# Transformer decoder layer with self-attention, cross-attention and quantised feed-forward

A Trainium2 kernel in raw Bass, and a series of changes to it. Each change is traced through the code, then its result is given.

Three functions, `self_attention`, `cross_attention` and `feed_forward`, each open a block of their own in which SP issues the loads and stores, PE transposes and multiplies, and ACT, DVE and (where printed) Pool do the elementwise work. `self_attention` takes `GB` = 4 samples per group and keeps one `y` for the whole group, stored under the semaphore `stored`. The other two take sample after sample through four slots, with `x_in[:, b, :]`, `y[:, b, :]`, `loaded[b]` and `stored[b]` for slot b. Inside each block, all ordering between engines comes from explicit semaphores: `y_ready` lets SP store a finished `y`, and the counts in `stored` and `loaded` tell DVE when it may write `y` and read `x_in` again. At the end of each block SP waits for its stores.

## The inputs

The reference program's inputs, by name, type and shape:

~~~text
x: float32 [64, 128, 256]
ctx_1024: float32 [64, 128, 256]
L0_attn_Wq: float32 [256, 1024]
L0_attn_Wkv: float32 [256, 2048]
L0_attn_Wo: float32 [1024, 256]
L0_attn_bo: float32 [256]
L0_xattn_Wq: float32 [256, 256]
L0_xattn_Wk: float32 [256, 256]
L0_xattn_Wv: float32 [256, 256]
L0_xattn_Wo: float32 [256, 256]
L0_xattn_q_norm_w: float32 [16]
L0_xattn_k_norm_w: float32 [16]
L0_ffn_w_gate: float32 [704, 256]
L0_ffn_w_up: float32 [704, 256]
L0_ffn_w_down: float32 [256, 704]
~~~

## The kernel

This version passes the check below. Parts that the changes do not touch are left out, as marked.

~~~python
from contextlib import ExitStack
import numpy as np
import concourse.bass as bass
from concourse import mybir
ALU = mybir.AluOpType
ACT = mybir.ActivationFunctionType
AX = mybir.AxisListType
F32 = mybir.dt.float32
F32R = mybir.dt.float32r
I32 = mybir.dt.int32
P = 128
GB = 4
LN_EPS = 1e-5
RMS_EPS = 1e-6
def f32(ap):
    return ap.bitcast(F32)
def every_group(eng, groups, body):
    body(0, True, groups == 1)
    if groups > 2:
        with eng.Fori(1, groups - 1) as g:
            body(g, False, False)
    if groups > 1:
        body(groups - 1, False, True)
# ... lines 24 to 28 left out
    def __init__(self, eng, sem, per, waited=None):
        self.eng, self.sem, self.per, self.n, self.waited = eng, sem, per, 0, waited
    def group(self, g):
        assert self.n in (0, self.per), self.n
        self.g, self.n = g, 0
# ... lines 34 to 37 left out
RSQRT_LINKS = 2 + 3 * 3
# ... lines 39 to 45 left out
NORM_LINKS = 1 + 3 + RSQRT_LINKS
def layernorm_stats(nc, link, y, ln, eps):
    for b in range(GB):
        last = nc.vector.bn_stats(ln["stats"][:, b, :], y[:, b, :])
    link(last)
    link.eng.sem_inc(link.waited, 1)
    for b in range(GB):
        last = nc.vector.bn_aggr(ln["mv"][:, b, :], ln["stats"][:, b, :])
# ... lines 54 to 61 left out
def norm_tiles(sb, tag):
    return {"stats": sb(f"{tag}_stats", [P, GB, 6]), "mv": sb(f"{tag}_mv", [P, GB, 2]),
            "var": sb(f"{tag}_var", [P, GB]), "rstd": sb(f"{tag}_rstd", [P, GB]), "tmp": sb(f"{tag}_tmp", [P, GB])}
def self_attention(nc, x_dram, wq_dram, wkv_dram, wo_dram, bo_dram, ident_dram, out_dram):
    B, S, D = x_dram.shape
    inner = wq_dram.shape[1]
    HD = 64
    SCALE = float(HD) ** -0.5
    KC = D // P
    PAIRS = inner // P
    HEADS = inner // HD
    G = B // GB
    T = GB * S
    VC = HD + 1
# ... lines 76 to 78 left out
    with ExitStack() as ctx:
        def sb(name, shape, dt=F32):
            return ctx.enter_context(nc.sbuf_tensor("a_" + name, shape, dt))
        def bank(name):
            return ctx.enter_context(nc.psum_tensor("a_" + name, [P, 512], F32))
        def sem(name):
            return ctx.enter_context(nc.semaphore("a_" + name))
# ... lines 86 to 89 left out
        ident = sb("ident", [P, P])
        x_in = sb("x_in", [P, GB, D])
        x_res = sb("x_res", [P, GB, D])
        xt_hi, xt_lo = sb("xt_hi", [P, KC, T], F32R), sb("xt_lo", [P, KC, T], F32R)
        qt, kt = sb("qt", [P, 2, T]), sb("kt", [P, 2, T])
# ... lines 95 to 107 left out
        pv_bank = [o_bank, k_bank]
        x_in_loaded, x_res_loaded, stored = sem("x_in_loaded"), sem("x_res_loaded"), sem("stored")
        w_loaded = [sem("w_loaded0"), sem("w_loaded1")]
        const_loaded = sem("const_loaded")
# ... lines 112 to 118 left out
        xt_hi_ready, q_ready, ot_hi_ready, v_ready = sem("xt_hi_ready"), sem("q_ready"), sem("ot_hi_ready"), sem("v_ready")
        probs_ready = [sem("probs_ready0"), sem("probs_ready1")]
        xt_lo_ready, k_ready, ot_lo_ready = sem("xt_lo_ready"), sem("k_ready"), sem("ot_lo_ready")
        max_ready = sem("max_ready")
        shifted = [sem("shifted0"), sem("shifted1")]
        pt_ready = [sem("pt_ready0"), sem("pt_ready1")]
        recip_ready = sem("recip_ready")
        o_ready = [sem("o_ready0"), sem("o_ready1")]
        y_added, y_ready, ln_link, stats_waited = sem("y_added"), sem("y_ready"), sem("ln_link"), sem("stats_waited")
        def columns(t, i):
            return t[:, :, i * inner:(i + 1) * inner]
        def staged(i):
            return stage[:, i % 2, :].rearrange("p (c n) -> p c n", c=PAIRS if i == 3 else KC)
        weights = [
            (wq_dram.rearrange("(c p) n -> p c n", p=P), columns(w_hi, 0), columns(w_lo, 0)),
            (wkv_dram[:, 0:inner].rearrange("(c p) n -> p c n", p=P), columns(w_hi, 1), columns(w_lo, 1)),
            (wkv_dram[:, inner:2 * inner].rearrange("(c p) n -> p c n", p=P), columns(w_hi, 2), columns(w_lo, 2)),
            (wo_dram.rearrange("(c p) n -> p c n", p=P), wo_hi[:, :, :], wo_lo[:, :, :]),
        ]
        block = ctx.enter_context(nc.Block())
        @block.sync
        def _(sp):
            sp.dma_start(x_in[:, :, :], x_g[0]).then_inc(x_in_loaded, 16)
            sp.dma_start(ident[:, :], ident_dram).then_inc(const_loaded, 16)
            sp.dma_start(bo[:, :], bo_dram.rearrange("(o n) -> o n", o=1).broadcast_to([P, D])).then_inc(const_loaded, 16)
            for i, (src, _, _) in enumerate(weights):
                if i >= 2:
                    sp.wait_ge(w_lo_ready, i - 1)
                sp.dma_start(staged(i), src).then_inc(w_loaded[i % 2], 16)
            def group(g, first, last):
                if not first:
                    sp.wait_ge(y_added, 2 * g)
                sp.dma_start(x_res[:, :, :], x_g[g]).then_inc(x_res_loaded, 16)
                if not last:
                    sp.wait_ge(xt_done, 2 * g + 2)
                    sp.dma_start(x_in[:, :, :], x_g[g + 1]).then_inc(x_in_loaded, 16)
                if not first:
                    sp.wait_ge(y_ready, g)
                    sp.dma_start(out_g[g - 1], y[:, :, :]).then_inc(stored, 16)
            every_group(sp, G, group)
            sp.wait_ge(y_ready, G)
            sp.dma_start(out_g[G - 1], y[:, :, :]).then_inc(stored, 16)
            sp.wait_ge(stored, 16 * G)
        @block.tensor
        def _(pe):
            def transpose_x(g, c, dst):
                for b in range(GB):
                    last = nc.tensor.transpose(dst[:, b * P:(b + 1) * P], x_in[:, b, c * P:(c + 1) * P], ident[:, :])
                last.then_inc(xt_done, 1)
            def xt(c, cols=slice(0, T)):
                return xt_hi[:, c, cols], xt_lo[:, c, cols]
            def w(c, at, n):
                return w_hi[:, c, at:at + n], w_lo[:, c, at:at + n]
            def project_q(p):
                for c in range(KC):
                    last = split_matmuls(nc, q_bank[:, 0:T], w(c, p * P, P), xt(c), c == 0, c == KC - 1)
                last.then_inc(q_done, 1)
            def project_k(p):
                for c in range(KC):
                    last = split_matmuls(nc, k_bank[:, 0:T], w(c, inner + p * P, P), xt(c), c == 0, c == KC - 1)
                last.then_inc(k_done, 1)
            def project_v(job):
                for i in range(2):
                    b = job % 2 * 2 + i
                    for c in range(KC):
# ... lines 184 to 284 left out
        def _(act):
            def split_x(g, c, src):
                act.wait_ge(xt_done, 2 * g + c + 1)
                nc.scalar.activation(xt_hi[:, c, :], src[:, 0:T], ACT.Copy).then_inc(xt_hi_ready, 1)
            def keep_q(k, p):
                act.wait_ge(q_done, k + 1)
                nc.scalar.activation(qt[:, p % 2, :], q_bank[:, 0:T], ACT.Copy).then_inc(q_ready, 1)
            def keep_v(g, job):
                act.wait_ge(v_done, g * 8 + job + 1)
                b, h = job % 2 * 2, job // 2 * 4
                for i in range(2):
                    last = nc.scalar.activation(v[:, b + i, h:h + 4, 0:HD],
                                                f_bank[:, i * 256:(i + 1) * 256].rearrange("p (h d) -> p h d", h=4), ACT.Copy)
                last.then_inc(v_ready, 1)
            def split_o(k, p):
                act.wait_ge(ot_done, k)
                nc.scalar.activation(ot_hi[:, (p - 1) % PAIRS, :], f_bank[:, 0:T], ACT.Copy).then_inc(ot_hi_ready, 1)
            def group(g, first, last_group):
                for p in range(PAIRS):
                    k = g * PAIRS + p
                    if not (first and p == 0):
                        split_o(k, p)
                    if p < 7 or not last_group:
                        keep_q(k + 1, p + 1)
                    for s in range(2):
                        act.wait_ge(shifted[s], k + 1)
                        nc.scalar.activation(probs[:, s, :, :], probs[:, s, :, :], ACT.Exp, scale=SCALE).then_inc(probs_ready[s], 1)
                    if p < 6:
                        keep_v(g, p + 2)
                    elif p == 7 and not last_group:
                        keep_v(g + 1, 0)
                    if p == 6 and not last_group:
                        split_x(g + 1, 0, f_bank)
                        split_x(g + 1, 1, o_bank)
                    act.wait_ge(t_done[0], k + 1)
                    nc.scalar.activation(pt[:, 0, :, :], t_bank[0][:, :].rearrange("p (b q) -> p b q", b=GB),
                                         ACT.Copy).then_inc(pt_ready[0], 1)
                    if p == 7 and not last_group:
                        keep_v(g + 1, 1)
            split_x(0, 0, f_bank)
            split_x(0, 1, o_bank)
            for i, (_, hi, _) in enumerate(weights):
                act.wait_ge(w_loaded[i % 2], 16 * (i // 2 + 1))
                nc.scalar.activation(hi, staged(i), ACT.Copy).then_inc(w_hi_ready, 1)
                if i == 2:
                    keep_q(0, 0)
                    keep_v(0, 0)
                    keep_v(0, 1)
            every_group(act, G, group)
            split_o(G * PAIRS, PAIRS)
        @block.vector
        def _(dve):
            link = Links(dve, ln_link, NORM_LINKS, stats_waited)
            def split_x(g, c, src):
                dve.wait_ge(xt_hi_ready, 2 * g + c + 1)
                nc.vector.tensor_tensor(xt_lo[:, c, :], src[:, 0:T], f32(xt_hi[:, c, :]), ALU.subtract).then_inc(xt_lo_ready, 1)
            def keep_k(k, p):
                dve.wait_ge(k_done, k + 1)
                nc.vector.tensor_copy(kt[:, p % 2, :], k_bank[:, 0:T]).then_inc(k_ready, 1)
            def split_o(k, p):
                dve.wait_ge(ot_hi_ready, k)
                at = (p - 1) % PAIRS
                nc.vector.tensor_tensor(ot_lo[:, at, :], f_bank[:, 0:T], f32(ot_hi[:, at, :]), ALU.subtract).then_inc(ot_lo_ready, 1)
            def add_residual(g):
                dve.wait_ge(x_res_loaded, 16 * (g + 1))
                dve.wait_ge(stored, 16 * g)
                for half, src in ((0, o_bank), (1, f_bank)):
                    dve.wait_ge(wo_done, 2 * g + half + 1)
                    rows = slice(2 * half, 2 * half + 2)
                    nc.vector.tensor_tensor(y[:, rows, :], src[:, 0:2 * D].rearrange("p (b d) -> p b d", b=2),
                                            x_res[:, rows, :], ALU.add).then_inc(y_added, 1)
            def finish_norm(g):
                link.group(g)
                dve.wait_ge(y_added, 2 * g + 2)
                link(nc.vector.tensor_tensor(y[:, :, :], y[:, :, :], bo[:, :].unsqueeze(1).to_broadcast([P, GB, D]), ALU.add))
                layernorm_stats(nc, link, y, ln, LN_EPS)
                layernorm_apply(nc, y, ln).then_inc(y_ready, 1)
            def group(g, first, last_group):
                for p in range(PAIRS):
                    k = g * PAIRS + p
                    dve.wait_ge(s_done, k + 1)
                    for s in range(2):
                        sc = s_bank[s][:, :].rearrange("p (b n) -> p b n", b=GB)
                        nc.vector.reduce_max(mx[:, s, :], sc, AX.X).then_inc(max_ready, 1)
                        dve.wait_ge(max_ready, 2 * k + s + 1)
                        nc.vector.tensor_tensor(probs[:, s, :, :], sc, mx[:, s, :].unsqueeze(2).to_broadcast([P, GB, P]),
                                                ALU.subtract).then_inc(shifted[s], 1)
                    if not (first and p == 0):
# ... lines 373 to 404 left out
def cross_attention(nc, x_dram, ctx_dram, wqt_dram, wkt_dram, wvt_dram, wot_dram, q_norm_dram, k_norm_dram,
                    rope_dram, ident_dram, out_dram):
    B, S, D = x_dram.shape
    HD = 16
    HEADS = D // HD
    SCALE = float(HD) ** -0.5
    KC = D // P
    G = B // GB
    VC = HD + 1
    NV = 4
    assert S == P and D == 2 * P and HEADS == 16
    with ExitStack() as ctx:
        def sb(name, shape, dt=F32):
            return ctx.enter_context(nc.sbuf_tensor("c_" + name, shape, dt))
        def bank(name):
            return ctx.enter_context(nc.psum_tensor("c_" + name, [P, 512], F32))
        def sem(name):
            return ctx.enter_context(nc.semaphore("c_" + name))
        stage = sb("stage", [P, 4, KC, D])
        wq_hi, wq_lo = sb("wq_hi", [P, KC, D], F32R), sb("wq_lo", [P, KC, D], F32R)
        wkv_hi, wkv_lo = sb("wkv_hi", [P, KC, 2 * D], F32R), sb("wkv_lo", [P, KC, 2 * D], F32R)
        wo_hi, wo_lo = sb("wo_hi", [P, KC, D], F32R), sb("wo_lo", [P, KC, D], F32R)
        ident = sb("ident", [P, P])
        rope = sb("rope", [P, 2, 2, HD])
        norm_w = sb("norm_w", [P, 2, 2, HD])
        rope_w = sb("rope_w", [P, 2, 2, HD])
        consts = sb("consts", [P, 3, 2 * HEADS])
        x_in, ctx_in = sb("x_in", [P, GB, D]), sb("ctx_in", [P, GB, D])
        xt_hi, xt_lo = sb("xt_hi", [P, 2, KC, P], F32R), sb("xt_lo", [P, 2, KC, P], F32R)
        qk_raw, qk_sq = sb("qk_raw", [P, 2, HEADS, HD]), sb("qk_sq", [P, 2, HEADS, HD])
        qk_cos, qk_sin = sb("qk_cos", [P, 2, HEADS, HD]), sb("qk_sin", [P, 2, HEADS, HD])
        ms, rms, rms_h, rms_t = (sb(name, [P, 2 * HEADS]) for name in ("ms", "rms", "rms_h", "rms_t"))
        q_mask = sb("q_mask", [P, NV * (D + HD)])
        k_rot = sb("k_rot", [P, D])
        qt, kt = sb("qt", [P, KC, NV, P]), sb("kt", [P, KC, P])
        v = sb("v", [P, 2, HEADS, VC])
        probs = sb("probs", [P, 2, NV, P])
        pt = sb("pt", [P, KC, 2, NV, P])
        mx = sb("mx", [P, 2, NV])
        rsum = sb("rsum", [P, HEADS])
        o_norm = sb("o_norm", [P, D])
        ot_hi, ot_lo = sb("ot_hi", [P, KC, P], F32R), sb("ot_lo", [P, KC, P], F32R)
        y = sb("y", [P, GB, D])
        stats, mv = sb("stats", [P, 6]), sb("mv", [P, 2])
        var, rstd, var_h, var_t = (sb(name, [P, 1]) for name in ("var", "rstd", "var_h", "var_t"))
        s_bank = [bank("s_bank0"), bank("s_bank1")]
        t_bank = [bank("t_bank0"), bank("t_bank1")]
        m_bank = [bank(f"m_bank{i}") for i in range(4)]
        loaded, stored = [sem(f"loaded{b}") for b in range(GB)], [sem(f"stored{b}") for b in range(GB)]
        w_loaded, const_loaded, rope_loaded = sem("w_loaded"), sem("const_loaded"), sem("rope_loaded")
        w_hi_ready, w_lo_ready = sem("w_hi_ready"), sem("w_lo_ready")
        consts_ready, consts_filled, rope_ready = sem("consts_ready"), sem("consts_filled"), sem("rope_ready")
        xt_done, qkv_done, qk_done = sem("xt_done"), sem("qkv_done"), sem("qk_done")
        s_done = sem("s_done")
        t_done = [sem("t_done0"), sem("t_done1")]
        pv_done, ot_done, wo_done = sem("pv_done"), sem("ot_done"), sem("wo_done")
        xt_hi_ready, qkv_kept, qk_ready, ot_hi_ready = sem("xt_hi_ready"), sem("qkv_kept"), sem("qk_ready"), sem("ot_hi_ready")
        probs_ready = [sem("probs_ready0"), sem("probs_ready1")]
        pt_ready = [sem("pt_ready0"), sem("pt_ready1")]
        xt_lo_ready, ms_ready, ot_lo_ready = sem("xt_lo_ready"), sem("ms_ready"), sem("ot_lo_ready")
        max_ready, shifted = sem("max_ready"), [sem("shifted0"), sem("shifted1")]
        recip_ready, o_ready = sem("recip_ready"), sem("o_ready")
        y_added, stats_ready, var_ready, y_ready = sem("y_added"), sem("stats_ready"), sem("var_ready"), sem("y_ready")
        stats_waited = sem("stats_waited")
        sum_ready, mv_ready = sem("sum_ready"), sem("mv_ready")
        rotated, rstd_ready = sem("rotated"), sem("rstd_ready")
        rms_link, var_link = sem("rms_link"), sem("var_link")
        weights = [(wqt_dram, wq_hi[:, :, :], wq_lo[:, :, :]), (wkt_dram, wkv_hi[:, :, 0:D], wkv_lo[:, :, 0:D]),
                   (wvt_dram, wkv_hi[:, :, D:2 * D], wkv_lo[:, :, D:2 * D]), (wot_dram, wo_hi[:, :, :], wo_lo[:, :, :])]
        block = ctx.enter_context(nc.Block())
        @block.sync
        def _(sp):
            def load(n, b):
                sp.dma_start(x_in[:, b, :], x_dram[n]).then_inc(loaded[b], 16)
                sp.dma_start(ctx_in[:, b, :], ctx_dram[n]).then_inc(loaded[b], 16)
            sp.dma_start(ident[:, :], ident_dram).then_inc(const_loaded, 16)
            load(0, 0)
            for i, (src, _, _) in enumerate(weights):
                sp.dma_start(stage[:, i, :, :], src.rearrange("(c p) n -> p c n", p=P)).then_inc(w_loaded, 16)
            sp.dma_start(rope[:, :, :, :], rope_dram).then_inc(rope_loaded, 16)
            for i, w in enumerate((q_norm_dram, k_norm_dram)):
                row = w.rearrange("(o n) -> o n", o=1)
                sp.dma_start(norm_w[:, 0, i, :], row.broadcast_to([P, HD])).then_inc(rope_loaded, 16)
                for half in range(2):
                    to, at = half * HD // 2, (1 - half) * HD // 2
                    sp.dma_start(norm_w[:, 1, i, to:to + HD // 2],
                                 row[:, at:at + HD // 2].broadcast_to([P, HD // 2])).then_inc(rope_loaded, 16)
            for b in range(1, GB):
                load(b, b)
            def group(g, first, last):
                for b in range(GB):
                    n = g * GB + b
                    if not (first and b == 0):
                        sp.wait_ge(y_ready, n)
                        prev = (b - 1) % GB
                        sp.dma_start(out_dram[n - 1], y[:, prev, :]).then_inc(stored[prev], 16)
                        if b == 0 or not last:
                            load(n + 3, prev)
            every_group(sp, G, group)
            sp.wait_ge(y_ready, B)
            sp.dma_start(out_dram[B - 1], y[:, GB - 1, :]).then_inc(stored[GB - 1], 16)
            for b in range(GB):
                sp.wait_ge(stored[b], 16 * G)
        @block.tensor
        def _(pe):
            def transpose_in(n, b, g):
                pe.wait_ge(loaded[b], 32 * (g + 1))
                for i, src in enumerate((x_in, ctx_in)):
                    for c in range(KC):
                        at = (i * KC + c) * P
                        last = nc.tensor.transpose(m_bank[2][:, at:at + P], src[:, b, c * P:(c + 1) * P], ident[:, :])
                last.then_inc(xt_done, 1)
            def project(n):
                pe.wait_ge(xt_lo_ready, n + 1)
                for i, (dst, hi, lo) in enumerate(((m_bank[0][:, 0:D], wq_hi, wq_lo), (m_bank[1][:, 0:2 * D], wkv_hi, wkv_lo))):
                    for c in range(KC):
                        last = split_matmuls(nc, dst, (xt_hi[:, i, c, :], xt_lo[:, i, c, :]), (hi[:, c, :], lo[:, c, :]),
                                             c == 0, c == KC - 1)
                last.then_inc(qkv_done, 1)
            def transpose_qk(n):
                pe.wait_ge(rotated, n + 1)
                pe.wait_ge(qkv_kept, n + 1)
                for c in range(KC):
                    for w in range(NV):
                        nc.tensor.transpose(m_bank[c][:, w * P:(w + 1) * P],
# ... lines 530 to 659 left out
        def _(dve):
            def split_in(n):
                dve.wait_ge(xt_hi_ready, n + 1)
                nc.vector.tensor_tensor(xt_lo[:, :, :, :].rearrange("p i c t -> p (i c t)"), m_bank[2][:, :],
                                        f32(xt_hi[:, :, :, :]).rearrange("p i c t -> p (i c t)"), ALU.subtract).then_inc(xt_lo_ready, 1)
            def sum_squares(n):
                dve.wait_ge(qkv_kept, n + 1)
                nc.vector.reduce_sum(ms[:, :], qk_sq[:, :, :, :].rearrange("p i h d -> p (i h) d"), AX.X).then_inc(sum_ready, 1)
                dve.wait_ge(sum_ready, n + 1)
                nc.vector.tensor_scalar(ms[:, :], ms[:, :], 1.0 / HD, RMS_EPS, ALU.mult, ALU.add).then_inc(ms_ready, 1)
            def shift(n, c):
                dve.wait_ge(s_done, 2 * n + c + 1)
                for s in range(2):
                    sc = s_bank[s][:, :].rearrange("p (w k) -> p w k", w=NV)
                    nc.vector.reduce_max(mx[:, s, :], sc, AX.X).then_inc(max_ready, 1)
                    dve.wait_ge(max_ready, 4 * n + 2 * c + s + 1)
                    nc.vector.tensor_tensor(probs[:, s, :, :], sc, mx[:, s, :].unsqueeze(2).to_broadcast([P, NV, P]),
                                            ALU.subtract).then_inc(shifted[s], 1)
            def split_o(n):
                dve.wait_ge(ot_hi_ready, n + 1)
                nc.vector.tensor_tensor(ot_lo[:, :, :].rearrange("p c t -> p (c t)"), m_bank[3][:, 0:D],
                                        f32(ot_hi[:, :, :]).rearrange("p c t -> p (c t)"), ALU.subtract).then_inc(ot_lo_ready, 1)
            def add_residual(n, b, g):
                dve.wait_ge(wo_done, n + 1)
                dve.wait_ge(loaded[b], 32 * (g + 1))
                dve.wait_ge(stored[b], 16 * g)
                nc.vector.tensor_tensor(y[:, b, :], m_bank[3][:, 0:D], x_in[:, b, :], ALU.add).then_inc(y_added, 1)
                dve.wait_ge(y_added, n + 1)
                nc.vector.bn_stats(stats[:, :], y[:, b, :]).then_inc(stats_ready, 1)
                dve.wait_ge(stats_ready, n + 1)
                dve.sem_inc(stats_waited, 1)
                nc.vector.bn_aggr(mv[:, :], stats[:, :]).then_inc(mv_ready, 1)
                dve.wait_ge(mv_ready, n + 1)
                nc.vector.tensor_scalar(var[:, :], mv[:, 1:2], LN_EPS, None, ALU.add).then_inc(var_ready, 1)
            def apply_norm(n, b):
                dve.wait_ge(rstd_ready, n + 1)
                nc.vector.tensor_scalar(y[:, b, :], y[:, b, :], mv[:, 0:1], rstd[:, 0:1],
                                        ALU.subtract, ALU.mult).then_inc(y_ready, 1)
            def normalise_o(n):
                dve.wait_ge(pv_done, n + 1)
                pv = m_bank[3][:, 0:HEADS * VC].rearrange("p (h c) -> p h c", h=HEADS)
                nc.vector.reciprocal(rsum[:, :], pv[:, :, HD]).then_inc(recip_ready, 1)
                dve.wait_ge(recip_ready, n + 1)
                nc.vector.tensor_tensor(o_norm[:, :].rearrange("p (h d) -> p h d", h=HEADS), pv[:, :, 0:HD],
                                        rsum[:, :].unsqueeze(2).to_broadcast([P, HEADS, HD]), ALU.mult).then_inc(o_ready, 1)
            def group(g, first, last_group):
                for b in range(GB):
                    n = g * GB + b
# ... lines 708 to 733 left out
        def _(pool):
            RMS_LINKS, VAR_LINKS = 7, 4
            def after(sem, value, ins):
                ins.then_inc(sem, 1)
                pool.wait_ge(sem, value)
# ... lines 739 to 793 left out
BLOCK = 16
QUANT_LINKS = 8
def quantise(nc, link, t, src, blocks, per_block=BLOCK):
    s, rs, s_hi, s_lo = (t[k][:, 0:blocks] for k in ("s", "rs", "s_hi", "s_lo"))
    v, m, q = (t[k][:, 0:blocks * per_block] for k in ("v", "m", "q"))
    link(nc.vector.tensor_reduce(s, src, AX.X, ALU.max, apply_absolute_value=True))
    link(nc.vector.tensor_scalar(s, s, 1.0 / 6.0, 1e-12, ALU.mult, ALU.max))
    nc.vector.reciprocal(rs, s)
    link(nc.vector.tensor_scalar(s_hi.bitcast(I32), s.bitcast(I32), -(1 << 14), None, ALU.bitwise_and))
    nc.vector.tensor_scalar(rs, rs, 1.0 - 2.0 ** -23, None, ALU.mult)
    link(nc.vector.tensor_tensor(s_lo, s, s_hi, ALU.subtract))
    link(nc.vector.tensor_tensor(v.rearrange("p (n k) -> p n k", k=per_block), src,
                                 rs.unsqueeze(2).to_broadcast([P, blocks, per_block]), ALU.mult))
    link(nc.vector.tensor_scalar(m.bitcast(I32), v.bitcast(I32), 0x7F800000, None, ALU.bitwise_and))
    link(nc.vector.tensor_scalar(m, m, 1.0, 1.5 * 2.0 ** 22, ALU.max, ALU.mult))
    link(nc.vector.tensor_tensor(v, v, m, ALU.add))
    return nc.vector.tensor_tensor(q, v, m, ALU.subtract)
# ... lines 811 to 816 left out
def feed_forward(nc, x_dram, gate_dram, up_dram, down_dram, ident_dram, out_dram):
    B, S, D = x_dram.shape
    F = gate_dram.shape[0]
    G = B // GB
    KC = D // P
    HALF = F // 2
    FC = -(-F // P)
    TAIL = F - (FC - 1) * P
    WT = 2 * F // P
    XB, HB = D // BLOCK, F // BLOCK
    assert S == P and 2 * F == WT * P and TAIL == 64 and HALF <= 512
    with ExitStack() as ctx:
        def sb(name, shape, dt=F32):
            return ctx.enter_context(nc.sbuf_tensor("f_" + name, shape, dt))
        def bank(name, n=1):
            return ctx.enter_context(nc.psum_tensor("f_" + name, [P, n, 512], F32))
        def sem(name):
            return ctx.enter_context(nc.semaphore("f_" + name))
        def quant_tiles(tag, blocks):
            shapes = {"s": blocks, "rs": blocks, "s_hi": blocks, "s_lo": blocks, "v": blocks * BLOCK, "m": blocks * BLOCK, "q": blocks * BLOCK}
            return {k: sb(f"{tag}_{k}", [P, n]) for k, n in shapes.items()}
# ... lines 838 to 843 left out
        qw = quant_tiles("qw", XB * 4)
        x_in = sb("x_in", [P, GB, D])
        xq = sb("xq", [P, 2, D])
        xt = sb("xt", [P, 2, KC, P], F32R)
# ... lines 848 to 856 left out
        w_banks = [g_bank, u_bank]
        loaded, stored = [sem(f"loaded{b}") for b in range(GB)], [sem(f"stored{b}") for b in range(GB)]
        const_loaded, gu_loaded, down_loaded, consts_filled = sem("const_loaded"), sem("gu_loaded"), sem("down_loaded"), sem("consts_filled")
        wq_ready, w_rescaled, wt_done, wt_kept = sem("wq_ready"), sem("w_rescaled"), sem("wt_done"), sem("wt_kept")
# ... lines 861 to 866 left out
        xq_ready, hq_ready, rstd_ready, var_link = sem("xq_ready"), sem("hq_ready"), sem("rstd_ready"), sem("var_link")
        mv_ready = sem("mv_ready")
        W_COLS = 4 * D
        gu_pieces = [(a, min(W_COLS, WT * D - a)) for a in range(0, WT * D, W_COLS)]
        down_pieces = [(a, F) for a in range(0, KC * F, F)]
        pieces = gu_pieces + down_pieces
        def gu_blocks():
            for i in range(2):
                for c in range(KC):
                    for t in range(WT):
                        yield i, t * D + c * P, wgu[:, i, c, t * P:(t + 1) * P], P
        def down_blocks():
            for i in range(2):
                for c in range(FC):
                    for t in range(KC):
                        rows = TAIL if c == FC - 1 else P
                        yield i, t * F + c * P, wd[0:rows, i, c, t * P:(t + 1) * P], rows
        w_blocks = [list(gu_blocks()), list(down_blocks())]
        W_BATCH = 4
        block = ctx.enter_context(nc.Block())
        @block.sync
        def _(sp):
            whole = F // P * P
            full = F // P
            tiles = w_src[:, :].rearrange("p (t k) -> p t k", k=D)
            sp.dma_start(tiles[:, 0:full, :], gate_dram[0:whole].rearrange("(t p) k -> p t k", p=P)).then_inc(gu_loaded, 16)
            sp.dma_start(tiles[0:TAIL, full, :], gate_dram[whole:F]).then_inc(gu_loaded, 16)
            sp.dma_start(tiles[TAIL:P, full, :], up_dram[0:P - TAIL]).then_inc(gu_loaded, 16)
            sp.dma_start(tiles[:, full + 1:WT, :], up_dram[P - TAIL:F].rearrange("(t p) k -> p t k", p=P)).then_inc(gu_loaded, 16)
            sp.dma_start(ident[:, :], ident_dram).then_inc(const_loaded, 16)
            for b in range(GB):
                sp.dma_start(x_in[:, b, :], x_dram[b]).then_inc(loaded[b], 16)
            sp.wait_ge(wq_ready, len(gu_pieces))
            sp.dma_start(w_src[:, 0:KC * F].rearrange("p (t k) -> p t k", k=F),
                         down_dram.rearrange("(t p) k -> p t k", p=P)).then_inc(down_loaded, 16)
            def group(g, first, last):
                for b in range(GB):
                    n = g * GB + b
                    if not (first and b == 0):
                        sp.wait_ge(y_ready, n)
                        prev = (b - 1) % GB
                        sp.dma_start(out_dram[n - 1], y[:, prev, :]).then_inc(stored[prev], 16)
                        if b == 0 or not last:
                            sp.dma_start(x_in[:, prev, :], x_dram[n + 3]).then_inc(loaded[prev], 16)
            every_group(sp, G, group)
            sp.wait_ge(y_ready, B)
            sp.dma_start(out_dram[B - 1], y[:, GB - 1, :]).then_inc(stored[GB - 1], 16)
            for b in range(GB):
                sp.wait_ge(stored[b], 16 * G)
        @block.tensor
        def _(pe):
            def transpose_x(n):
                pe.wait_ge(xq_ready, n + 1)
                for i in range(2):
                    for c in range(KC):
                        at = (i * KC + c) * P
                        last = nc.tensor.transpose(x_bank[:, 0, at:at + P], xq[:, i, c * P:(c + 1) * P], ident[:, :])
                last.then_inc(xt_done, 1)
            def gate_up(n):
                pe.wait_ge(xt_ready, n + 1)
                for i, dst in enumerate((g_bank, u_bank)):
                    for j in range(2):
                        at = (2 * i + j) * HALF
                        for c in range(KC):
                            last = split_matmuls(nc, dst[:, j, 0:HALF], (xt[:, 0, c, :], xt[:, 1, c, :]),
                                                 (wgu[:, 0, c, at:at + HALF], wgu[:, 1, c, at:at + HALF]), c == 0, c == KC - 1)
                last.then_inc(gu_done, 1)
            def transpose_h(n):
                pe.wait_ge(hq_ready, n + 1)
                order = [(i, c) for i in range(2) for c in range(FC - 1)] + [(0, FC - 1), (1, FC - 1)]
                for at, (i, c) in enumerate(order):
# ... lines 938 to 987 left out
        def _(act):
            def keep_xt(n):
                act.wait_ge(xt_done, n + 1)
                nc.scalar.activation(xt[:, :, :, :].rearrange("p i c t -> p (i c t)"), x_bank[:, 0, :], ACT.Copy).then_inc(xt_ready, 1)
            def keep_ht(n):
                act.wait_ge(ht_done, n + 1)
                whole = 2 * (FC - 1)
                flat, src = ht[:, :, :].rearrange("p c t -> p (c t)"), h_bank[:, :, :].rearrange("p b n -> p (b n)")
                nc.scalar.activation(flat[:, 0:whole * P], src[:, 0:whole * P], ACT.Copy)
                nc.scalar.activation(flat[0:TAIL, whole * P:], src[0:TAIL, whole * P:2 * FC * P], ACT.Copy).then_inc(ht_ready, 1)
            batch = 0
            for which in w_blocks:
                for k in range(0, len(which), W_BATCH):
                    act.wait_ge(wt_done, batch + 1)
                    for j, (_, _, dst, rows) in enumerate(which[k:k + W_BATCH]):
                        last = nc.scalar.activation(dst, w_banks[batch % 2][0:rows, 0, j * P:(j + 1) * P], ACT.Copy)
                    last.then_inc(wt_kept, 1)
                    batch += 1
            keep_xt(0)
            def group(g, first, last_group):
                for b in range(GB):
                    n = g * GB + b
                    act.wait_ge(gu_done, n + 1)
                    nc.scalar.activation(silu[:, :].rearrange("p (j k) -> p j k", j=2), g_bank[:, :, 0:HALF], ACT.Silu).then_inc(silu_ready, 1)
                    if not last_group or b + 1 < GB:
                        keep_xt(n + 1)
                    if not (first and b == 0):
                        keep_ht(n - 1)
            every_group(act, G, group)
            keep_ht(B - 1)
        @block.vector
        def _(dve):
            link_w, link_x, link_h = Links(dve, w_link, 0), Links(dve, qx_link, QUANT_LINKS), Links(dve, qh_link, QUANT_LINKS)
            link_w.g = 0
            def quantise_x(n, b, g):
                dve.wait_ge(loaded[b], 16 * (g + 1))
                if not (isinstance(n, int) and n == 0):
                    dve.wait_ge(xq_ready, n)
                link_x.group(n)
                quantise(nc, link_x, qx, x_in[:, b, :].rearrange("p (n k) -> p n k", k=BLOCK), XB).then_inc(qx_ready, 1)
            def hidden(n):
                dve.wait_ge(silu_ready, n + 1)
                nc.vector.tensor_tensor(h[:, :].rearrange("p (j k) -> p j k", j=2), u_bank[:, :, 0:HALF],
                                        silu[:, :].rearrange("p (j k) -> p j k", j=2), ALU.mult).then_inc(h_ready, 1)
                dve.wait_ge(h_ready, n + 1)
                if not (isinstance(n, int) and n == 0):
                    dve.wait_ge(hq_ready, n)
                link_h.group(n)
                quantise(nc, link_h, qh, h[:, :].rearrange("p (n k) -> p n k", k=BLOCK), HB).then_inc(qh_ready, 1)
            def add_residual(n, b, g):
                dve.wait_ge(down_done, n + 1)
                dve.wait_ge(stored[b], 16 * g)
                nc.vector.tensor_tensor(y[:, b, :], x_bank[:, 0, 0:D], x_in[:, b, :], ALU.add).then_inc(y_added, 1)
                dve.wait_ge(y_added, n + 1)
                nc.vector.bn_stats(stats[:, :], y[:, b, :]).then_inc(stats_ready, 1)
                dve.wait_ge(stats_ready, n + 1)
                dve.sem_inc(stats_waited, 1)
                nc.vector.bn_aggr(mv[:, :], stats[:, :]).then_inc(mv_ready, 1)
                dve.wait_ge(mv_ready, n + 1)
                nc.vector.tensor_scalar(var[:, :], mv[:, 1:2], LN_EPS, None, ALU.add).then_inc(var_ready, 1)
            def apply_norm(n, b):
                dve.wait_ge(rstd_ready, n + 1)
                nc.vector.tensor_scalar(y[:, b, :], y[:, b, :], mv[:, 0:1], rstd[:, 0:1], ALU.subtract, ALU.mult).then_inc(y_ready, 1)
            for i, (at, n) in enumerate(pieces):
                if i == 0:
                    dve.wait_ge(gu_loaded, 64)
                if i == len(gu_pieces):
                    dve.wait_ge(down_loaded, 16)
                if i >= 1:
                    dve.wait_ge(w_rescaled, i)
                quantise(nc, link_w, qw, w_src[:, at:at + n].rearrange("p (n k) -> p n k", k=BLOCK), n // BLOCK).then_inc(wq_ready, 1)
            quantise_x(0, 0, 0)
            quantise_x(1, 1, 0)
            def group(g, first, last_group):
                for b in range(GB):
                    n = g * GB + b
                    hidden(n)
                    if not (first and b == 0):
                        add_residual(n - 1, (b - 1) % GB, g + (b - 1) // GB)
                    if not last_group or b + 2 < GB:
                        quantise_x(n + 2, (b + 2) % GB, g + (b + 2) // GB)
                    if not (first and b == 0):
                        apply_norm(n - 1, (b - 1) % GB)
            every_group(dve, G, group)
            add_residual(B - 1, GB - 1, G - 1)
            apply_norm(B - 1, GB - 1)
        @block.gpsimd
        def _(pool):
            VAR_LINKS = 4
            def rescale_x(n):
                pool.wait_ge(qx_ready, n + 1)
                if not (isinstance(n, int) and n == 0):
                    pool.wait_ge(xt_done, n)
                rescale(nc, qx, XB, xq).then_inc(xq_ready, 1)
            def rescale_h(n):
                pool.wait_ge(qh_ready, n + 1)
                if not (isinstance(n, int) and n == 0):
                    pool.wait_ge(ht_done, n)
                rescale(nc, qh, HB, hq).then_inc(hq_ready, 1)
            def after(value, ins):
                ins.then_inc(var_link, 1)
                pool.wait_ge(var_link, value)
            def rstd_of(n):
                base = n * VAR_LINKS
                pool.wait_ge(var_ready, n + 1)
                nc.gpsimd.tensor_tensor(var_h[:, :], var[:, :], consts[:, 1, :], ALU.mult)
                after(base + 1, nc.gpsimd.tensor_tensor(rstd[:, :], var[:, :], consts[:, 0, :], ALU.pow))
                after(base + 2, nc.gpsimd.tensor_tensor(var_t[:, :], rstd[:, :], rstd[:, :], ALU.mult))
                after(base + 3, nc.gpsimd.tensor_tensor(var_t[:, :], var_t[:, :], var_h[:, :], ALU.mult))
                after(base + 4, nc.gpsimd.tensor_tensor(var_t[:, :], var_t[:, :], consts[:, 2, :], ALU.add))
                nc.gpsimd.tensor_tensor(rstd[:, :], rstd[:, :], var_t[:, :], ALU.mult).then_inc(rstd_ready, 1)
            for i, value in enumerate((-0.5, -0.5, 1.5)):
                last = nc.gpsimd.memset(consts[:, i, :], value)
            last.then_inc(consts_filled, 1)
            pool.wait_ge(consts_filled, 1)
            for i, (at, n) in enumerate(pieces):
                pool.wait_ge(wq_ready, i + 1)
                if i == len(gu_pieces):
                    pool.wait_ge(wt_done, len(w_blocks[0]) // W_BATCH)
                rescale(nc, qw, n // BLOCK, w_q[:, :, at:at + n]).then_inc(w_rescaled, 1)
            rescale_x(0)
            rescale_x(1)
            def group(g, first, last_group):
                for b in range(GB):
                    n = g * GB + b
                    rescale_h(n)
                    if not last_group or b + 2 < GB:
                        rescale_x(n + 2)
                    if not (first and b == 0):
                        rstd_of(n - 1)
            every_group(pool, G, group)
            rstd_of(B - 1)
def decoder_layer(nc, x, ctx, wq, wkv, wo, bo, xwq_t, xwk_t, xwv_t, xwo_t, q_norm, k_norm, gate, up, down, rope, ident, out):
    x1 = nc.dram_tensor("x1", list(x.shape), F32).ap()
    x2 = nc.dram_tensor("x2", list(x.shape), F32).ap()
# ... lines 1123 to 1133 left out
def kernel(x, ctx_1024, L0_attn_Wq, L0_attn_Wkv, L0_attn_Wo, L0_attn_bo, L0_xattn_Wq, L0_xattn_Wk, L0_xattn_Wv, L0_xattn_Wo,
# ... lines 1135 to 1147 left out
    aps = [nc.dram_tensor(name, a.shape, mybir.dt.from_np(a.dtype), kind="ExternalInput").ap() for name, a in arrays.items()]
    out = nc.dram_tensor("out", x.shape, F32, kind="ExternalOutput").ap()
# ... lines 1150 to 1153 left out
~~~

## The check

Each version is built for the chip and then run in the instruction-level simulator with its race detector on. The run must end, and the outputs must be finite and agree with the reference within bounds. A version can fail by a data race (a PSUM bank conflict among them), a semaphore race, a deadlock, NaN or inf, wrong values, a read of memory that it has not written, or a refusal by the build. The simulator fills memory that was never written with NaN and refuses most reads of bytes that still belong to an earlier tile.

## Change 1, to the kernel above

~~~diff
--- before.py
+++ after.py
@@ -138,6 +138,7 @@
         block = ctx.enter_context(nc.Block())
         @block.sync
         def _(sp):
+            sp.sem_inc(stored, 16)
             sp.dma_start(x_in[:, :, :], x_g[0]).then_inc(x_in_loaded, 16)
             sp.dma_start(ident[:, :], ident_dram).then_inc(const_loaded, 16)
             sp.dma_start(bo[:, :], bo_dram.rearrange("(o n) -> o n", o=1).broadcast_to([P, D])).then_inc(const_loaded, 16)
@@ -158,7 +159,7 @@
             every_group(sp, G, group)
             sp.wait_ge(y_ready, G)
             sp.dma_start(out_g[G - 1], y[:, :, :]).then_inc(stored, 16)
-            sp.wait_ge(stored, 16 * G)
+            sp.wait_ge(stored, 16 * (G + 1))
         @block.tensor
         def _(pe):
             def transpose_x(g, c, dst):
@@ -347,7 +348,7 @@
                 nc.vector.tensor_tensor(ot_lo[:, at, :], f_bank[:, 0:T], f32(ot_hi[:, at, :]), ALU.subtract).then_inc(ot_lo_ready, 1)
             def add_residual(g):
                 dve.wait_ge(x_res_loaded, 16 * (g + 1))
-                dve.wait_ge(stored, 16 * g)
+                dve.wait_ge(stored, 16 * (g + 1))
                 for half, src in ((0, o_bank), (1, f_bank)):
                     dve.wait_ge(wo_done, 2 * g + half + 1)
                     rows = slice(2 * half, 2 * half + 2)
@@ -477,6 +478,8 @@
             def load(n, b):
                 sp.dma_start(x_in[:, b, :], x_dram[n]).then_inc(loaded[b], 16)
                 sp.dma_start(ctx_in[:, b, :], ctx_dram[n]).then_inc(loaded[b], 16)
+            for b in range(GB):
+                sp.sem_inc(stored[b], 16)
             sp.dma_start(ident[:, :], ident_dram).then_inc(const_loaded, 16)
             load(0, 0)
             for i, (src, _, _) in enumerate(weights):
@@ -504,7 +507,7 @@
             sp.wait_ge(y_ready, B)
             sp.dma_start(out_dram[B - 1], y[:, GB - 1, :]).then_inc(stored[GB - 1], 16)
             for b in range(GB):
-                sp.wait_ge(stored[b], 16 * G)
+                sp.wait_ge(stored[b], 16 * (G + 1))
         @block.tensor
         def _(pe):
             def transpose_in(n, b, g):
@@ -682,7 +685,7 @@
             def add_residual(n, b, g):
                 dve.wait_ge(wo_done, n + 1)
                 dve.wait_ge(loaded[b], 32 * (g + 1))
-                dve.wait_ge(stored[b], 16 * g)
+                dve.wait_ge(stored[b], 16 * (g + 1))
                 nc.vector.tensor_tensor(y[:, b, :], m_bank[3][:, 0:D], x_in[:, b, :], ALU.add).then_inc(y_added, 1)
                 dve.wait_ge(y_added, n + 1)
                 nc.vector.bn_stats(stats[:, :], y[:, b, :]).then_inc(stats_ready, 1)
@@ -886,6 +889,8 @@
         block = ctx.enter_context(nc.Block())
         @block.sync
         def _(sp):
+            for b in range(GB):
+                sp.sem_inc(stored[b], 16)
             whole = F // P * P
             full = F // P
             tiles = w_src[:, :].rearrange("p (t k) -> p t k", k=D)
@@ -912,7 +917,7 @@
             sp.wait_ge(y_ready, B)
             sp.dma_start(out_dram[B - 1], y[:, GB - 1, :]).then_inc(stored[GB - 1], 16)
             for b in range(GB):
-                sp.wait_ge(stored[b], 16 * G)
+                sp.wait_ge(stored[b], 16 * (G + 1))
         @block.tensor
         def _(pe):
             def transpose_x(n):
@@ -1036,7 +1041,7 @@
                 quantise(nc, link_h, qh, h[:, :].rearrange("p (n k) -> p n k", k=BLOCK), HB).then_inc(qh_ready, 1)
             def add_residual(n, b, g):
                 dve.wait_ge(down_done, n + 1)
-                dve.wait_ge(stored[b], 16 * g)
+                dve.wait_ge(stored[b], 16 * (g + 1))
                 nc.vector.tensor_tensor(y[:, b, :], x_bank[:, 0, 0:D], x_in[:, b, :], ALU.add).then_inc(y_added, 1)
                 dve.wait_ge(y_added, n + 1)
                 nc.vector.bn_stats(stats[:, :], y[:, b, :]).then_inc(stats_ready, 1)
~~~

The change has the SP engine add 16 to `stored` or each `stored[b]` at the start of all three blocks, and raises every wait on these semaphores by 16. Two things are to be checked: whether each `add_residual` still writes `y` only after the earlier store from the same bytes has finished, and whether the early `sem_inc` is ordered against the stores' own increments of the same semaphore.

In `self_attention`, `sp.sem_inc(stored, 16)` is SP's first statement, with no wait ahead of it, and each store from `y` adds 16. The store of group g waits for `y_ready` at g + 1, which comes from `finish_norm(g)`, and that waits for `y_added` at `2 * g + 2`. So while `add_residual(g)` waits, at most 16 + 16 * g can have been added. `wait_ge(stored, 16 * (g + 1))` asks for all of it, so every earlier store has finished. At g = 0 the `sem_inc` alone meets it, and no circle arises. In the other two blocks slot b has had g stores before sample 4g + b, and 16 + 16 * g is again the whole count.

Each `sem_inc` precedes every DMA of its block in SP's program. The first store of slot b also stands behind `wait_ge(y_ready, n)` with n = b + 1, and that of `self_attention` behind `y_ready` at 1, past the DVE wait at 16. The order is fixed. Each semaphore gets G stores, so the closing waits at `16 * (G + 1)` match the total.

Verdict: it passes the check.

Result: the version passed the check.

## Change 2, to the kernel above

~~~diff
--- before.py
+++ after.py
@@ -138,6 +138,7 @@
         block = ctx.enter_context(nc.Block())
         @block.sync
         def _(sp):
+            sp.sem_inc(stored, 16)
             sp.dma_start(x_in[:, :, :], x_g[0]).then_inc(x_in_loaded, 16)
             sp.dma_start(ident[:, :], ident_dram).then_inc(const_loaded, 16)
             sp.dma_start(bo[:, :], bo_dram.rearrange("(o n) -> o n", o=1).broadcast_to([P, D])).then_inc(const_loaded, 16)
~~~

The change has the SP engine add 16 to `stored` at the start of `self_attention` and leaves the waits on `stored` as they were. Two things are to be checked: whether `wait_ge(stored, 16 * g)` in `add_residual` implies that the store of group `g - 1` has finished reading `y`, and whether SP's last `wait_ge(stored, 16 * G)` covers the final store.

`sp.sem_inc(stored, 16)` runs before anything else in SP's program, so `stored` holds 16 with no store issued. The store of group 0 is issued in SP's `group(1)` after `sp.wait_ge(y_ready, 1)` and takes the count from 16 to 32 when it ends. DVE reaches `add_residual(1)` and executes `dve.wait_ge(stored, 16 * g)` with g = 1, a wait for 16. The `sem_inc` has met that already, so the wait says nothing about the store.

The other waits there do not help. In SP's `group(1)` the loads of `x_res` and `x_in` are both issued ahead of the store, so `x_res_loaded` at 32 does not follow it, and `wo_done` guards the banks being read. The first `tensor_tensor`, half 0, then writes `y[:, 0:2, :]` while the DMA may still be reading those bytes for `out_g[0]`.

SP's closing wait has the same shortfall: the total is 16 + 16 * G, and `16 * G` is reached with one store outstanding. That lies at the end of the block, while the unordered write to `y` comes in `add_residual(1)`.

Verdict: it fails with a data race.

Result: the version failed with a data race.

~~~text
RaceCondition: Single-core race (core 0)
WRITE(a_y) without proper synchronization with prior op READ(a_y) that updates a_stored to 32, but this WRITE only waited on a_stored >= 16. The prior op is SDMA packets on HWDGE queue of SP (qSPDynamicHW) engines 0,1,2,3,4,5,6,7,8,9,10,11,12,13,14,15 (#11 on engine 0).
Prior Instruction I-95 :  SP DMACopy out=[dt.float32@x1_set:R[SP_tmp_93][[256, 128], [32768, 4], [1, 256]], R64[SP_bcreg1_lo:SP_bcreg1_hi]] in=[dt.float32@a_y_set:[[1024, 128], [256, 4], [1, 256]], R64[SP_bcreg1_lo:SP_bcreg1_hi]] queue=qSPDynamicHW mode=Copy oob_is_err=True cce_op=AluOpType.bypass single_packet=False ant_dge_precooked=True  update:S[a_stored]+=16
[cut]
~~~

## Change 3, on top of change 1

~~~diff
--- before.py
+++ after.py
@@ -685,7 +685,7 @@
             def add_residual(n, b, g):
                 dve.wait_ge(wo_done, n + 1)
                 dve.wait_ge(loaded[b], 32 * (g + 1))
-                dve.wait_ge(stored[b], 16 * (g + 1))
+                dve.wait_ge(stored[b], 16 * g)
                 nc.vector.tensor_tensor(y[:, b, :], m_bank[3][:, 0:D], x_in[:, b, :], ALU.add).then_inc(y_added, 1)
                 dve.wait_ge(y_added, n + 1)
                 nc.vector.bn_stats(stats[:, :], y[:, b, :]).then_inc(stats_ready, 1)
~~~

The change lowers the wait on `stored[b]` in `cross_attention`'s `add_residual` from `16 * (g + 1)` to `16 * g`, with the initial `sem_inc` of 16 kept. Two things are to be checked: whether the write to `y[:, b, :]` comes after the previous group's store from that slot has finished, and whether SP's closing waits at `16 * (G + 1)` match the total added to each `stored[b]`.

In `cross_attention` SP's `group` stores sample n - 1 from `y[:, prev, :]` and then calls `load(n + 3, prev)`, which fills `x_in` and `ctx_in` of that slot and adds 32 to `loaded[prev]`. Thus the load of sample 4g + b follows the store of sample 4(g - 1) + b from the same slot. With the `sem_inc` kept, `wait_ge(stored[b], 16 * g)` proves only g - 1 stores. The line above it, `dve.wait_ge(loaded[b], 32 * (g + 1))`, needs g + 1 complete pairs of loads, and the next pair waits for a later `y_ready`.

Store and load each span 128 partitions, so each uses all 16 engines of SP's queue. The Trainium skill, "DMA: Bandwidth & Descriptors", states that there a later descriptor's completion implies that an earlier one has finished reading. The store has therefore read all of `y[:, b, :]` before DVE writes it.

Each `stored[b]` gets 16 from `sem_inc` and 16 from each of G stores: slots 0 to 2 once per group, slot 3 in G - 1 groups and once after them. The total equals `16 * (G + 1)`, which SP awaits for every slot.

Verdict: it passes the check.

Result: the version passed the check.
